# A change to a kernel

A Trainium2 kernel in Tile for eight cores. Each change is traced through the code before it is run; then its result is given, and at the end why.

## The inputs

From the reference program:

~~~python
kernel_name = 'mk_conv_attn_hybrid_d2_conv_nhwc256_r4_6891e7'
~~~

The reference program's inputs, by name, type and shape, before any split over the cores:

~~~text
x: bfloat16 [32, 16, 16, 64]
L0_conv_w_q: bfloat16 [1, 1, 64, 256]
L0_conv_w_k: bfloat16 [1, 1, 64, 256]
L0_conv_w_v: bfloat16 [1, 1, 64, 256]
L0_conv_w_local: bfloat16 [3, 3, 256, 256]
L0_conv_b_local: bfloat16 [256]
L0_conv_w_out: bfloat16 [1, 1, 256, 64]
L0_conv_b_out: bfloat16 [64]
L1_attn_gamma: bfloat16 [64]
L1_attn_beta: bfloat16 [64]
L1_attn_Wq: bfloat16 [64, 256]
L1_attn_Wk: bfloat16 [64, 256]
L1_attn_Wv: bfloat16 [64, 256]
L1_attn_Wg: bfloat16 [64, 256]
L1_attn_bg: bfloat16 [256]
L1_attn_Wo: bfloat16 [256, 64]
L1_attn_bo: bfloat16 [64]
L1_ffn_router_w: bfloat16 [8, 64]
L1_ffn_w1: bfloat16 [8, 682, 64]
L1_ffn_w2: bfloat16 [8, 64, 682]
L1_ffn_w3: bfloat16 [8, 682, 64]
~~~

## The kernel

This version passes the check below. Parts that the changes do not touch are left out, as marked.

~~~python
import concourse.bass as bass
import concourse.tile as tile
from concourse import mybir
from concourse.masks import make_identity
ALL8 = ("core_a", "core_b", "hbm")
GROUPS = [list(range(8))]
F32 = mybir.dt.float32
BF = mybir.dt.bfloat16
U32 = mybir.dt.uint32
I32 = mybir.dt.int32
U16 = mybir.dt.uint16
ACT = mybir.ActivationFunctionType
OP = mybir.AluOpType
AX = mybir.AxisListType
NE, H = 8, 682
NT = 23
NSL = 24 * 128
RND = 12582912.0
CH = [(0, 128), (128, 128), (256, 128), (384, 128), (512, 128), (640, 42)]
def input_shard_spec():
    return {"x": (ALL8, None, None, None)}
def bcast(ap, axis, n):
    a = ap.unsqueeze(axis)
    shape = list(a.shape)
    shape[axis] = n
    return a.to_broadcast(shape)
def kernel(tc, ins, outs):
    nc = tc.nc
    ins = {k: v[tuple(slice(None) for _ in v.shape)] for k, v in ins.items()}
    with tc.sbuf_pool(name="const", bufs=1) as cp, tc.sbuf_pool(name="work", bufs=1) as wp:
        _body(tc, nc, ins, outs, cp, wp)
def _body(tc, nc, ins, outs, cp, wp):
    V, S, G, T = nc.vector, nc.scalar, nc.gpsimd, nc.tensor
    ident = cp.tile([128, 128], BF, name="ident")
    G.memset(ident[:], 0.0)
    idi = G.affine_select(out=ident[:], in_=ident[:], pattern=[[-1, 128]], compare_op=OP.not_equal, fill=1.0, base=0, channel_multiplier=1)
    X = wp.tile([128, 8, 64], BF, name="X")
    nc.sync.dma_start(out=X[:].rearrange("p i c -> p (i c)"),
                      in_=ins["x"].rearrange("b h w c -> (b h w c)").rearrange("(p f) -> p f", p=128))
    wqk = cp.tile([64, 2, 256], BF, name="wqk")
    nc.sync.dma_start(out=wqk[:, 0, :], in_=ins["L0_conv_w_q"].rearrange("a b c d -> (a b c) d"))
    nc.sync.dma_start(out=wqk[:, 1, :], in_=ins["L0_conv_w_k"].rearrange("a b c d -> (a b c) d"))
    wv = cp.tile([128, 256], BF, name="wv")
# ... lines 44 to 46 left out
    wout = cp.tile([128, 2, 64], BF, name="wout")
    nc.sync.dma_start(out=wout[:], in_=ins["L0_conv_w_out"].rearrange("a b (k p) d -> p (a b k) d", p=128))
    wloc = cp.tile([128, 9, 2, 256], BF, name="wloc")
    nc.sync.dma_start(out=wloc[:], in_=ins["L0_conv_w_local"].rearrange("a b (k p) d -> p (a b) k d", p=128))
    bloc = cp.tile([128, 2], BF, name="bloc")
    vecs = cp.tile([128, 8], BF, name="vecs")
    rows = cp.tile([1, 2, 64], BF, name="rows")
    with nc.allow_non_contiguous_dma(reason="small vectors"):
# ... lines 55 to 57 left out
    with nc.allow_non_contiguous_dma(reason="small vectors"):
# ... lines 59 to 63 left out
    w1s = cp.tile([128, 4, 256], BF, name="w1s")
# ... lines 65 to 69 left out
    wo = cp.tile([128, 2, 64], BF, name="wo")
    nc.sync.dma_start(out=wo[:], in_=ins["L1_attn_Wo"].rearrange("(k p) d -> p k d", p=128))
    rw = cp.tile([8, 64], BF, name="rw")
    nc.sync.dma_start(out=rw[:], in_=ins["L1_ffn_router_w"])
    w13 = cp.tile([128, 8, 6, 2, 64], BF, name="w13")
# ... lines 75 to 80 left out
    w2n = cp.tile([128, 4, H], BF, name="w2n")
    nc.sync.dma_start(out=w2n[:], in_=ins["L1_ffn_w2"].rearrange("(q t) c h -> (t c) q h", t=2))
    pair = cp.tile([128, 64, 2], F32, name="pair")
    V.tensor_copy(out=pair[:], in_=bcast(ident[:].rearrange("p (a t) -> p a t", t=2)[:, :, 0], 2, 2))
    pair2 = cp.tile([128, 64, 2], F32, name="pair2")
    V.tensor_copy(out=pair2[:], in_=bcast(ident[:].rearrange("p (a t) -> p a t", t=2)[:, :, 1], 2, 2))
    V.tensor_tensor(out=pair[:], in0=pair[:], in1=pair2[:], op=OP.add)
    V.tensor_scalar(out=pair[:], in0=pair[:], scalar1=0.5, scalar2=None, op0=OP.mult)
    pairm = pair[:].rearrange("p a t -> p (a t)")
    sel = cp.tile([128, 8, 64], BF, name="sel")
    seli = V.tensor_tensor(out=sel[:], in0=bcast(ident[:, 0:8], 2, 64), in1=bcast(ident[:, 64:72], 2, 64), op=OP.add)
    eps_gn = cp.tile([128, 4], F32, name="eps_gn")
# ... lines 93 to 95 left out
    with tc.issue_after(seli.ins):
        for j in range(2):
            nm = wp.tile([128, 128], BF, name=f"nm{j}")
            V.memset(nm[:], 0.0)
            nms.append(nm)
    VB = wp.tile([128, 16, 4, 2, 33], BF, name="VB")
    pads = wp.tile([128, 4, 18, 18], BF, name="pads")
    cT = wp.tile([128, 8, 4, 16, 2], BF, name="cT")
    WE = cp.tile([128, 2, 3, 64], BF, name="WE")
# ... lines 105 to 112 left out
    def rsqrt(out, in_, bias, scale, tmp):
        S.activation(out=tmp, in_=in_, func=ACT.Ln, bias=bias, scale=scale)
        S.activation(out=out, in_=tmp, func=ACT.Exp, scale=-0.5)
    with tc.psum_pool(name="psA", bufs=4) as pp:
        def bank(dt=F32):
            return pp.tile([128, 512 if dt == F32 else 1024], dt, name="ps", tag="ps", bufs=3)
# ... lines 119 to 123 left out
        st = wp.tile([128, 4, 6], F32, name="st")
        mv = wp.tile([128, 4, 2], F32, name="mv")
# ... lines 126 to 129 left out
        me = wp.tile([128, 2, 4], F32, name="me")
        V.tensor_copy(out=me[:, 0, :], in_=mv[:, :, 0])
        V.tensor_tensor(out=me[:, 1, :], in0=mv[:, :, 0], in1=mv[:, :, 0], op=OP.mult)
        V.tensor_tensor(out=me[:, 1, :], in0=me[:, 1, :], in1=mv[:, :, 1], op=OP.add)
        gps = bank()
        T.matmul(out=gps[:, 0:8], lhsT=pairm, rhs=me[:].rearrange("p a b -> p (a b)"), start=True, stop=True)
        gm = wp.tile([128, 8], F32, name="gm")
        V.tensor_copy(out=gm[:], in_=gps[:, 0:8])
        gv = wp.tile([128, 4], F32, name="gv")
        V.tensor_tensor(out=gv[:], in0=gm[:, 0:4], in1=gm[:, 0:4], op=OP.mult)
        V.tensor_tensor(out=gv[:], in0=gm[:, 4:8], in1=gv[:], op=OP.subtract)
        V.tensor_scalar(out=gv[:], in0=gv[:], scalar1=0.0, scalar2=None, op0=OP.max)
        rs = wp.tile([128, 4], F32, name="rs")
        rt = wp.tile([128, 4], F32, name="rt")
        rsqrt(rs[:], gv[:], eps_gn[:, 0:1], 1.0, rt[:])
        nb = wp.tile([128, 4], F32, name="nb")
        V.scalar_tensor_tensor(out=nb[:], in0=gm[:, 0:4], scalar=-1.0, in1=rs[:], op0=OP.mult, op1=OP.mult)
        xin = xT[:].rearrange("p (i b y x) -> p b x y i", i=8, b=4, x=2)
        xw = wp.tile([128, 4, 2, 16, 8], BF, name="xw")
# ... lines 149 to 156 left out
        wT = cp.tile([32, 2, 8, 64], BF, name="wT")
# ... lines 158 to 162 left out
        S.copy(out=wT[:].rearrange("p a b c -> p (a b c)"), in_=wTp[0:32, :])
# ... lines 164 to 167 left out
        A = cp.tile([128, 256], BF, name="A")
        S.copy(out=A[:], in_=Ap[:, 0:256])
        wvT = cp.tile([128, 2, 64], BF, name="wvT")
# ... lines 171 to 173 left out
        S.copy(out=wvT[:].rearrange("p a b -> p (a b)"), in_=wvp[:, 0:128])
        GT = cp.tile([128, 9, 2, 64], BF, name="GT")
        for t0 in (0, 4, 8):
# ... lines 177 to 193 left out
        S.copy(out=WE[0:64].rearrange("p a b c -> p (a b c)"), in_=wep[0:64, 0:384])
        S.copy(out=WE[64:128, 0].rearrange("p b c -> p (b c)"), in_=wep[64:128, 0:192])
        ones = cp.tile([1, 128], BF, name="ones")
# ... lines 197 to 200 left out
        T.matmul(out=bp[:, 0:64], lhsT=ones[:], rhs=rows[:, 0, :], start=False, stop=True)
        T.matmul(out=bp[:, 64:128], lhsT=ones[:], rhs=rows[:, 1, :], start=True, stop=True)
        bias = cp.tile([128, 2, 64], F32, name="bias")
        S.copy(out=bias[:].rearrange("p a b -> p (a b)"), in_=bp[:, 0:128])
        xb = wp.tile([128, 8, 64], F32, name="xb")
        xbi = G.tensor_tensor(out=xb[:], in0=X[:], in1=bcast(bias[:, 0, :], 1, 8), op=OP.add)
        def conv(bb):
            cps = bank()
            k = 0
            for dx in range(3):
                for part, dy in enumerate((0, 2)):
                    T.matmul(out=cps[0:64, :], lhsT=WE[:, part, dx, :], rhs=pads[:, 2 * bb:2 * bb + 2, dy:dy + 16, dx:dx + 16],
                             start=(k == 0), stop=(k == 5))
                    k += 1
            for b in range(2):
                S.copy(out=cT[0:64, :, 2 * bb + b].rearrange("p x y w -> p y w x"),
                       in_=cps[0:64, b * 256:b * 256 + 256].rearrange("p (y w x) -> p y w x", w=2, x=8))
        SC = 32 ** -0.5
        OT = wp.tile([128, 2, 8, 4, 16, 2], BF, name="OT")
        wv2 = wv[:].rearrange("p (q t d) -> p t q d", q=4, t=2)
        st8 = {}
        def keys(b):
            kp = ap.tile([128, 4, 2, 128], BF, name="kp", bufs=3)
# ... lines 224 to 236 left out
        def vals(b):
            vps = [bank(), bank()]
            for wy in range(2):
                for wx in range(2):
                    r = slice(wx * 64, wx * 64 + 64)
                    for h2 in range(2):
                        T.matmul(out=vps[wx][h2 * 64:h2 * 64 + 64, wy * 128:wy * 128 + 128],
                                 lhsT=xw[r, b, wx, wy * 8:wy * 8 + 8].rearrange("p y x -> p (y x)"), rhs=wv2[r, h2], start=True, stop=True)
            for wx in range(2):
                vv = vps[wx][:, 0:256].rearrange("p (w q d) -> p w q d", w=2, q=4)
                V.tensor_copy(out=VB[0:64, b * 4 + wx * 2:b * 4 + wx * 2 + 2, :, 0, 0:32], in_=vv[0:64])
                S.copy(out=VB[64:128, b * 4 + wx * 2:b * 4 + wx * 2 + 2, :, 1, 0:32], in_=vv[64:128])
        def scores(b):
            kp = st8[b]["kp"]
            D = [pp.tile([128, 512], F32, name="D", tag="D", bufs=4) for _ in range(2)]
            for wx in range(2):
                for wy in range(2):
                    for h2 in range(2):
                        r = slice(h2 * 64, h2 * 64 + 64)
                        T.matmul(out=D[h2][wy * 64:wy * 64 + 64, wx * 256:wx * 256 + 256],
                                 lhsT=xw[r, b, wx, wy * 8:wy * 8 + 8].rearrange("p y x -> p (y x)"),
                                 rhs=kp[r, :, wx, wy * 64:wy * 64 + 64],
                                 start=(wx == 0), stop=False, skip_group_check=True)
            nm = nms[b % 2]
            for h2 in range(2):
                V.tensor_reduce(out=nm[:, h2 * 64:h2 * 64 + 8], in_=D[h2][:].rearrange("p (q j) -> p q j", j=64), axis=AX.X, op=OP.max, negate=True)
            st8[b].update(D=D, nm=nm)
        def exps(b):
            D, nm = st8[b]["D"], st8[b]["nm"]
            nmp = bank(BF)
            T.transpose(out=nmp[:, 0:128], in_=nm[:], identity=ident[:])
            nmT = ap.tile([128, 128], BF, name="nmT")
            S.copy(out=nmT[:], in_=nmp[:, 0:128])
            P = ap.tile([128, 8, 2, 64], BF, name="P")
            for h2 in range(2):
                r = slice(h2 * 64, h2 * 64 + 64)
                T.matmul(out=D[h2][:], lhsT=nmT[r], rhs=sel[r].rearrange("p a b -> p (a b)"), start=False, stop=True, skip_group_check=True)
            for h2 in range(2):
                S.activation(out=P[:, :, h2, :], in_=D[h2][:].rearrange("p (q j) -> p q j", j=64), func=ACT.Exp, scale=SC)
            st8[b]["P"] = P
        def flip(b):
            P = st8[b]["P"]
            PTp = bank(BF)
            for q in range(8):
                T.transpose(out=PTp[:, q * 128:q * 128 + 128], in_=P[:, q].rearrange("p a b -> p (a b)"), identity=ident[:])
            PT = ap.tile([128, 8, 128], BF, name="PT")
            V.tensor_copy(out=PT[:].rearrange("p a b -> p (a b)"), in_=PTp[:])
            st8[b]["PT"] = PT
        def values(b):
            PT = st8[b]["PT"]
            st8[b]["on"] = []
            for wx in range(2):
                O = bank()
                for hq in range(4):
                    for wy in range(2):
                        T.matmul(out=O[wy * 64:wy * 64 + 64, hq * 66:hq * 66 + 66], lhsT=PT[:, wx * 4 + hq, wy * 64:wy * 64 + 64],
                                 rhs=VB[:, b * 4 + wx * 2 + wy, hq].rearrange("p a b -> p (a b)"), start=True, stop=True)
                Ov = O[:, 0:264].rearrange("p (h d) -> p h d", d=33)
                R = ap.tile([128, 8], F32, name="R", bufs=4)
                V.reciprocal(out=R[:], in_=Ov[:, :, 32])
                on = ap.tile([128, 8, 32], BF, name="on", bufs=4)
                V.tensor_tensor(out=on[:], in0=Ov[:, :, 0:32], in1=bcast(R[:], 2, 32), op=OP.mult)
                st8[b]["on"].append(on)
        def merge(b):
            otp = bank(BF)
            for wx in range(2):
                for kh in range(2):
                    T.transpose(out=otp[:, kh * 256 + wx * 128:kh * 256 + wx * 128 + 128],
                                in_=st8[b]["on"][wx][:, kh * 4:kh * 4 + 4].rearrange("p a b -> p (a b)"), identity=ident[:])
            for kh in range(2):
                S.copy(out=OT[:, kh, :, b].rearrange("p x y w -> p w y x"),
                       in_=otp[:, kh * 256:kh * 256 + 256].rearrange("p (w y x) -> p w y x", w=2, y=16))
        with tc.sbuf_pool(name="att", bufs=2) as ap:
            keys(0)
            for tau in range(6):
# ... lines 312 to 328 left out
        for i in range(8):
            T.matmul(out=x1p[:, i * 64:i * 64 + 64], lhsT=cT[:, i].rearrange("p b y w -> p (b y w)"), rhs=ident[:, 0:64], start=True, stop=False)
            for kh in range(2):
                T.matmul(out=x1p[:, i * 64:i * 64 + 64], lhsT=OT[:, kh, i].rearrange("p b y w -> p (b y w)"), rhs=wout[:, kh, :],
                         start=False, stop=(kh == 1))
        x1 = wp.tile([128, 512], BF, name="x1")
        V.tensor_tensor(out=x1[:], in0=x1p[:], in1=xb[:].rearrange("p a b -> p (a b)"), op=OP.add)
        with tc.issue_after(xbi.ins):
            F16 = mybir.dt.float16
            onesq = cp.tile([128, 128], BF, name="onesq")
            G.memset(onesq[:], 1.0)
            tri = cp.tile([128, 128], BF, name="tri")
            G.affine_select(out=tri[:], in_=onesq[:], pattern=[[1, 128]], compare_op=OP.is_gt, fill=0.0, base=0, channel_multiplier=-1)
            aa = cp.tile([128, 8, 16], F32, name="aa")
            V.tensor_reduce(out=aa[:, 0, :], in_=ident[:].rearrange("p (b a) -> p a b", a=16), axis=AX.X, op=OP.add)
            V.tensor_copy(out=aa[:, 1:8, :], in_=bcast(aa[:, 0, :], 1, 7))
            mask8 = cp.tile([128, 8], F32, name="mask8")
            V.tensor_reduce(out=mask8[:], in_=ident[:].rearrange("p (b a) -> p b a", a=16), axis=AX.X, op=OP.add)
            rep16 = cp.tile([16, 8, 16], F16, name="rep16")
            V.tensor_copy(out=rep16[:], in_=bcast(ident[0:16, 0:16], 1, 8))
            iot = cp.tile([128, NSL // 16], F32, name="iot")
            G.iota(iot[:], pattern=[[1, NSL // 16]], base=0, channel_multiplier=0, allow_small_or_imprecise_dtypes=True)
            ioth = cp.tile([128, NSL // 16], F16, name="ioth")
            V.tensor_copy(out=ioth[:], in_=iot[:])
            tokid = cp.tile([128, 8], F32, name="tokid")
            G.iota(tokid[:], pattern=[[128, 8]], base=0, channel_multiplier=1, allow_small_or_imprecise_dtypes=True)
            iota128 = cp.tile([128, 8], F32, name="iota128")
            V.tensor_scalar(out=iota128[:], in0=iot[:, 0:8], scalar1=128.0, scalar2=None, op0=OP.mult)
            cexc = cp.tile([128, 8, 8], F32, name="cexc")
            V.tensor_tensor(out=cexc[:], in0=bcast(iota128[:], 2, 8), in1=bcast(iota128[:], 1, 8), op=OP.is_gt)
            V.tensor_scalar(out=cexc[:], in0=cexc[:], scalar1=128.0, scalar2=None, op0=OP.mult)
            iota = iot[:, 0:8]
            rep = cp.tile([128, 4, 128], BF, name="rep")
            for g in range(4):
                V.tensor_copy(out=rep[:, g, :].rearrange("p (l t) -> p l t", t=32),
                              in_=bcast(ident[:, g * 32:g * 32 + 32], 1, 4))
            bd = wp.tile([128, 8, 4, 32], BF, name="bd")
            G.memset(bd[:], 0.0)
            fX = wp.tile([128, 3, 1024], BF, name="fX")
            G.memset(fX[:, 0, :], 0.0)
            G.memset(fX[:, 2, :], 0.0)
            WA = cp.tile([128, 8, 384 + H], BF, name="WA")
            G.memset(WA[:, :, 320:384], 0.0)
            vecf = cp.tile([128, 8], F32, name="vecf")
            V.tensor_copy(out=vecf[:, 0:4], in_=vecs[:, 0:4])
            V.tensor_scalar(out=vecf[:, 2:4], in0=vecf[:, 2:4], scalar1=0.5, scalar2=None, op0=OP.mult)
            V.tensor_scalar(out=wo[:], in0=wo[:], scalar1=0.5, scalar2=None, op0=OP.mult)
        def up_weights(es):
            for e in es:
                ps = pp.tile([128, 1024], BF, name="wps", tag="wps", bufs=1)
                for k, (o, n) in enumerate(CH):
                    T.transpose(out=ps[:, o:o + n], in_=w13[0:n, e, k].rearrange("p a b -> p (a b)"), identity=ident[0:n, 0:n])
                S.copy(out=WA[:, e, 384:384 + H], in_=ps[:, 0:H])
        def down_weights(ks):
            for k in ks:
                o, n = CH[k]
                ps = pp.tile([128, 1024], BF, name="wps", tag="wps", bufs=1)
                for q in range(4):
                    T.transpose(out=ps[0:n, q * 128:q * 128 + 128], in_=w2n[:, q, o:o + n], identity=ident[:])
                S.copy(out=WA[0:n, :, k * 64:k * 64 + 64], in_=ps[0:n, 0:512].rearrange("p (e c) -> p e c", c=64))
        t = wp.tile([128, 8, 64], BF, name="t")
        tf = t[:].rearrange("p a b -> p (a b)")
        with tc.collective(replica_groups=GROUPS, shared_outs=[tf], sems=1) as cc:
            (recv,) = cc.sems
            inc = cc.remote_dma_broadcast_einops(tf, x1[:], remote_sem=recv, rearrange="R (b S l) f -> S (l R b) f",
                                                 sizes={"b": 4, "l": 4})
            cc.wait_inc(recv, inc, acquire=[tf])
        def layernorm(src, out, scale, bias, tag):
            st = wp.tile([128, 8, 6], F32, name="lst" + tag)
            for i in range(8):
                V.bn_stats(out=st[:, i, :], in_=src[:, i, :])
            mean = wp.tile([128, 8], F32, name="lmean" + tag)
            var = wp.tile([128, 8], F32, name="lvar" + tag)
            d = wp.tile([128, 8], F32, name="ld" + tag)
            V.tensor_tensor(out=mean[:], in0=st[:, :, 1], in1=st[:, :, 4], op=OP.add)
            V.tensor_tensor(out=d[:], in0=st[:, :, 1], in1=st[:, :, 4], op=OP.subtract)
            V.tensor_tensor(out=var[:], in0=st[:, :, 2], in1=st[:, :, 5], op=OP.add)
            V.tensor_tensor(out=d[:], in0=d[:], in1=d[:], op=OP.mult)
            V.scalar_tensor_tensor(out=var[:], in0=d[:], scalar=16.0, in1=var[:], op0=OP.mult, op1=OP.add)
            V.tensor_scalar(out=mean[:], in0=mean[:], scalar1=0.5, scalar2=None, op0=OP.mult)
            r = wp.tile([128, 8], F32, name="lr" + tag)
            tmp = wp.tile([128, 8], F32, name="lt" + tag)
            rsqrt(r[:], var[:], bias, scale / 64.0, tmp[:])
            for i in range(8):
                V.tensor_scalar(out=out[:, i, :], in0=src[:, i, :], scalar1=mean[:, i:i + 1], scalar2=r[:, i:i + 1],
                                op0=OP.subtract, op1=OP.mult)
        mh = wp.tile([128, 8, 64], BF, name="mh")
        layernorm(t, mh, 1.0 + 1e-5, eps_gn[:, 1:2], "1")
        tb = wp.tile([128, 8, 64], F32, name="tb")
        G.tensor_tensor(out=tb[:], in0=t[:], in1=bcast(bias[:, 1, :], 1, 8), op=OP.add)
        mT = wp.tile([128, 8, 4, 32], BF, name="mT")
        mTf = mT[:].rearrange("p a b c -> p (a b c)")
        mp = bank(BF)
        for i in range(8):
            for u in (0, 64):
                T.transpose(out=mp[u:u + 64, i * 128:i * 128 + 128], in_=mh[:, i, :], identity=ident[:])
        for hh in range(2):
            V.tensor_scalar(out=mTf[:, hh * 512:hh * 512 + 512], in0=mp[:, hh * 512:hh * 512 + 512], scalar1=vecf[:, 0:1], scalar2=vecf[:, 1:2], op0=OP.mult, op1=OP.add)
        qk = [wp.tile([128, 8, 256], BF, name="q1"), wp.tile([128, 8, 256], BF, name="k1")]
        for hp in range(4):
            for j in range(2):
                r = slice(j * 64, j * 64 + 64)
                ps = bank()
                for hh in range(2):
                    h = hp * 2 + hh
                    for g in range(4):
                        T.matmul(out=ps[g * 32:g * 32 + 32, hh * 256:hh * 256 + 256], lhsT=w1s[r, j, h * 32:h * 32 + 32],
                                 rhs=mT[r, :, g, :], start=True, stop=True, tile_position=(j * 64, g * 32))
                dst = qk[j][:, hp * 2:hp * 2 + 2].rearrange("p a b -> p (a b)")
                if j == 0:
                    V.tensor_copy(out=dst, in_=ps[:])
                else:
                    S.copy(out=dst, in_=ps[:])
        lg = bank()
        for kh in range(2):
# ... lines 444 to 448 left out
        lgs = wp.tile([128, 64], F32, name="lgs")
        V.tensor_copy(out=lgs[:], in_=lg[:, 0:64])
        lga = wp.tile([128, 8, 64], F32, name="lga")
        with tc.collective(replica_groups=GROUPS, shared_outs=[lga[:]], sems=1) as cc:
            (recv,) = cc.sems
            inc = cc.remote_dma_broadcast_einops(lga[:], lgs[:], remote_sem=recv, repeat="R p f -> S p R f")
            cc.wait_inc(recv, inc, acquire=[lga[:]])
        vt = wp.tile([128, 8, 256], BF, name="vt")
        for ip in range(4):
            ps = bank()
            for j in range(2):
                T.matmul(out=ps[:, j * 256:j * 256 + 256], lhsT=mTf[0:64, (2 * ip + j) * 128:(2 * ip + j) * 128 + 128], rhs=w1s[0:64, 2, :], start=True, stop=True)
            V.tensor_copy(out=vt[:, 2 * ip:2 * ip + 2].rearrange("p a b -> p (a b)"), in_=ps[:])
        gt = wp.tile([128, 2, 1024], BF, name="gt")
        for kh in range(2):
            for n in range(2):
                ps = bank()
                T.matmul(out=ps[:], lhsT=w1s[64:128, 3, kh * 128:kh * 128 + 128], rhs=mTf[64:128, n * 512:n * 512 + 512], start=True, stop=True)
                tanhi = S.activation(out=gt[:, kh, n * 512:n * 512 + 512], in_=ps[:], func=ACT.Tanh, scale=0.5, bias=vecf[:, 2 + kh:3 + kh])
        SC1 = (32 * 256) ** -0.5
        ls = wp.tile([128, 64], F32, name="ls")
        V.tensor_reduce(out=ls[:], in_=lga[:].rearrange("p r f -> p f r"), axis=AX.X, op=OP.add)
        lsv = ls[:].rearrange("p (a t) -> p a t", t=32)
        lm = wp.tile([128, 2], F32, name="lm")
        V.tensor_reduce(out=lm[:], in_=lsv, axis=AX.X, op=OP.max)
        V.tensor_tensor(out=lsv, in0=lsv, in1=bcast(lm[:], 2, 32), op=OP.subtract)
        with tc.issue_after(tanhi.ins):
            expi = S.activation(out=ls[:], in_=ls[:], func=ACT.Exp, scale=SC1)
        with tc.issue_after(expi.ins):
            S.preload_act_table_set("natural_log_exp_and_others")
        lz = wp.tile([128, 2], F32, name="lz")
        V.tensor_reduce(out=lz[:], in_=lsv, axis=AX.X, op=OP.add)
        V.reciprocal(out=lz[:], in_=lz[:])
        at = wp.tile([128, 64], BF, name="at")
        V.tensor_tensor(out=at[:].rearrange("p (a t) -> p a t", t=32), in0=lsv, in1=bcast(lz[:], 2, 32), op=OP.mult)
        atT = wp.tile([128, 64], BF, name="atT")
        V.transpose(out=atT[:], in_=at[:])
        rp = bank()
        for g in range(4):
            T.matmul(out=rp[:, g * 64:g * 64 + 64], lhsT=rep[:, g, :], rhs=atT[:], start=True, stop=True)
        rpv = rp[:, 0:256].rearrange("p (g k s) -> p k g s", g=4, k=2)
        bdv = bd[:].rearrange("p (k g) l s -> p k g l s", k=2)
        for g in range(4):
            r = slice(g * 32, g * 32 + 32)
            if g % 2 == 0:
                V.tensor_copy(out=bdv[r, :, :, g, :], in_=rpv[r])
            else:
                S.copy(out=bdv[r, :, :, g, :], in_=rpv[r])
        og = wp.tile([128, 2, 1024], BF, name="og")
        for n in range(2):
            for kh in range(2):
                ps = bank()
                for ii in range(4):
                    i = n * 4 + ii
                    for h4 in range(4):
                        h = kh * 4 + h4
                        T.matmul(out=ps[h4 * 32:h4 * 32 + 32, ii * 128:ii * 128 + 128], lhsT=vt[:, i, h * 32:h * 32 + 32],
                                 rhs=bd[:, h].rearrange("p a b -> p (a b)"), start=True, stop=True)
                V.scalar_tensor_tensor(out=og[:, kh, n * 512:n * 512 + 512], in0=gt[:, kh, n * 512:n * 512 + 512], scalar=1.0,
                                       in1=ps[:], op0=OP.add, op1=OP.mult)
        x2p = bank()
        for i in range(8):
            for kh in range(2):
                T.matmul(out=x2p[:, i * 64:i * 64 + 64], lhsT=og[:, kh, i * 128:i * 128 + 128], rhs=wo[:, kh, :], start=(kh == 0), stop=(kh == 1))
        x2 = wp.tile([128, 8, 64], F32, name="x2")
        V.tensor_tensor(out=x2[:].rearrange("p a b -> p (a b)"), in0=x2p[:], in1=tb[:].rearrange("p a b -> p (a b)"), op=OP.add)
        fh = wp.tile([128, 8, 64], BF, name="fh")
        layernorm(x2, fh, 1.0, eps_gn[:, 0:1], "2")
        fT = fX[:, 1, :]
        fp = bank(BF)
        for i in range(8):
            for u in (0, 64):
                T.transpose(out=fp[u:u + 64, i * 128:i * 128 + 128], in_=fh[:, i, :], identity=ident[:])
        V.tensor_copy(out=fT, in_=fp[:])
        rwp = bank(BF)
        T.transpose(out=rwp[0:64, 0:8], in_=rw[:], identity=ident[0:8, 0:8])
        rwT = cp.tile([64, 8], BF, name="rwT")
        S.copy(out=rwT[:], in_=rwp[0:64, 0:8])
        lp = bank()
        for i in range(8):
            T.matmul(out=lp[:, i * 8:i * 8 + 8], lhsT=fX[0:64, 1, i * 128:i * 128 + 128], rhs=rwT[:], start=True, stop=True)
        rl = wp.tile([128, 8, 8], F32, name="rl")
        V.tensor_copy(out=rl[:].rearrange("p a b -> p (a b)"), in_=lp[:, 0:64])
        srt = wp.tile([128, 8, 8], F32, name="srt")
        idx = wp.tile([128, 8, 8], U32, name="idx")
        for i in range(8):
            V.max(out=srt[:, i, :], in_=rl[:, i, :])
            V.max_index(out=idx[:, i, :], in_max=srt[:, i, :], in_values=rl[:, i, :])
        idf = wp.tile([128, 8, 2], F32, name="idf")
        V.tensor_copy(out=idf[:], in_=idx[:, :, 0:2])
        ze = wp.tile([128, 8, 8], F32, name="ze")
        V.tensor_tensor(out=ze[:], in0=srt[:], in1=bcast(srt[:, :, 0], 2, 8), op=OP.subtract)
        zei = S.activation(out=ze[:], in_=ze[:], func=ACT.Exp)
        with tc.issue_after(zei.ins):
            S.preload_act_table_set("silu_and_others")
        zs = wp.tile([128, 8], F32, name="zs")
        V.tensor_reduce(out=zs[:], in_=ze[:], axis=AX.X, op=OP.add)
        z2 = wp.tile([128, 8], F32, name="z2")
        V.tensor_tensor(out=z2[:], in0=ze[:, :, 0], in1=ze[:, :, 1], op=OP.add)
        V.scalar_tensor_tensor(out=z2[:], in0=zs[:], scalar=1e-9, in1=z2[:], op0=OP.mult, op1=OP.add)
        V.reciprocal(out=z2[:], in_=z2[:])
        gk = wp.tile([128, 8, 2], F32, name="gk")
        V.tensor_tensor(out=gk[:], in0=ze[:, :, 0:2], in1=bcast(z2[:], 2, 2), op=OP.mult)
        oh = wp.tile([128, 2, 8, 8], F32, name="oh")
        V.tensor_tensor(out=oh[:], in0=bcast(bcast(iota, 1, 8), 1, 2), in1=bcast(idf[:].rearrange("p i k -> p k i"), 3, 8), op=OP.is_equal)
        M = wp.tile([128, 72], BF, name="M")
        V.memset(M[:, 64:72], 0.0)
        V.tensor_tensor(out=M[:, 0:64].rearrange("p (i e) -> p i e", e=8), in0=oh[:, 0], in1=oh[:, 1], op=OP.add)
        pfx = bank()
        T.matmul(out=pfx[:, 0:72], lhsT=tri[:], rhs=M[:], start=True, stop=False)
        for d in range(1, 9):
            T.matmul(out=pfx[:, 8 * d:72], lhsT=onesq[:], rhs=M[:, 0:72 - 8 * d], start=False, stop=(d == 8))
        gtc = wp.tile([128, 8, 8], F32, name="gtc")
        V.tensor_tensor(out=gtc[:], in0=bcast(pfx[:, 64:72], 2, 8), in1=bcast(iota128[:], 1, 8), op=OP.is_gt)
        tl = wp.tile([128, 8], F32, name="tl")
        V.tensor_reduce(out=tl[:], in_=gtc[:], axis=AX.X, op=OP.add)
        cum = wp.tile([128, 8, 8], F32, name="cum")
        V.tensor_tensor(out=cum[:], in0=cexc[:], in1=bcast(tl[:], 1, 8), op=OP.mult)
        base = wp.tile([128, 8], F32, name="base")
        V.tensor_reduce(out=base[:], in_=cum[:], axis=AX.X, op=OP.add)
        sl = wp.tile([128, 8, 8], F32, name="sl")
        V.tensor_tensor(out=sl[:], in0=pfx[:, 0:64].rearrange("p (i e) -> p i e", e=8), in1=bcast(base[:], 1, 8), op=OP.add)
        ete = wp.tile([1, 24, 8], F32, name="ete")
        bse = wp.tile([1, 8], F32, name="bse")
        V.tensor_scalar(out=bse[:], in0=base[0:1, :], scalar1=1.0 / 128.0, scalar2=None, op0=OP.mult)
        V.tensor_tensor(out=ete[:], in0=bcast(iot[0:1, 0:24], 2, 8), in1=bcast(bse[:], 1, 24), op=OP.is_ge)
        etf = wp.tile([1, 24], F32, name="etf")
        V.tensor_reduce(out=etf[:], in_=ete[:], axis=AX.X, op=OP.add)
        eti = wp.tile([1, 24], I32, name="eti")
        V.tensor_scalar(out=eti[:], in0=etf[:], scalar1=1.0, scalar2=None, op0=OP.subtract)
        ohs = wp.tile([128, 2, 8, 8], F32, name="ohs")
        V.tensor_tensor(out=ohs[:], in0=oh[:], in1=bcast(sl[:], 1, 2), op=OP.mult)
        slk = wp.tile([128, 2, 8], F32, name="slk")
        V.tensor_reduce(out=slk[:], in_=ohs[:], axis=AX.X, op=OP.add)
        sa = wp.tile([128, 2, 8], F32, name="sa")
        sb = wp.tile([128, 2, 8], F32, name="sb")
        V.tensor_scalar(out=sb[:], in0=slk[:], scalar1=1.0 / 16.0, scalar2=-15.0 / 32.0, op0=OP.mult, op1=OP.add)
        V.tensor_scalar(out=sb[:], in0=sb[:], scalar1=RND, scalar2=RND, op0=OP.add, op1=OP.subtract)
        V.scalar_tensor_tensor(out=sa[:], in0=sb[:], scalar=-16.0, in1=slk[:], op0=OP.mult, op1=OP.add)
        Ah = wp.tile([128, 16, 16], F16, name="Ah")
        V.tensor_tensor(out=Ah[:], in0=bcast(iot[:, 0:16], 1, 16), in1=bcast(sa[:].rearrange("p k i -> p (k i)"), 2, 16), op=OP.is_equal)
        Bh = wp.tile([128, 16, NSL // 16], F16, name="Bh")
        invp = bank()
        for j in range(16):
            k, i = j // 8, j % 8
            V.tensor_scalar(out=Bh[:, j, :], in0=ioth[:], scalar1=sb[:, k, i:i + 1], scalar2=tokid[:, i:i + 1], op0=OP.is_equal, op1=OP.mult)
            T.matmul(out=invp[0:16, 0:NSL // 16], lhsT=Ah[:, j, :], rhs=Bh[:, j, :], start=(j == 0), stop=(j == 15))
        invs = wp.tile([16, NSL // 16], F16, name="invs")
        V.tensor_copy(out=invs[:], in_=invp[0:16, 0:NSL // 16])
        invr = bank()
        T.matmul(out=invr[:, 0:NSL // 16], lhsT=rep16[:].rearrange("p g a -> p (g a)"), rhs=invs[:], start=True, stop=True)
        idxd = wp.tile([128, NSL // 16], U16, name="idxd")
        V.tensor_copy(out=idxd[:], in_=invr[:, 0:NSL // 16])
        Rm = wp.tile([128, 2, 8, 8], F32, name="Rm")
        V.tensor_tensor(out=Rm[:], in0=bcast(slk[:], 3, 8), in1=bcast(bcast(mask8[:], 1, 8), 1, 2), op=OP.mult)
        rip = bank()
        aaf = aa[:].rearrange("p g a -> p (g a)")
        for k in range(2):
            T.matmul(out=rip[k * 64:k * 64 + 64, 0:64], lhsT=aaf[:, 0:64], rhs=Rm[:, k].rearrange("p i b -> p (i b)"), start=True, stop=True)
        idxr = wp.tile([128, 68], U16, name="idxr")
        V.memset(idxr[:, 64:68], 0)
        V.tensor_copy(out=idxr[:, 0:64], in_=rip[:, 0:64])
        up_weights(range(8))
        down_weights(range(6))
    NB = 5
    wbs = []
    for j in range(NB):
        wb = wp.tile([128, 1152], BF, name=f"wb{j}")
        G.memset(wb[:, 384 + H:], 0.0)
        wbs.append(wb)
    YP = 3072
    Z = wp.tile([128, YP + 2 * NSL], BF, name="Z")
    G.memset(Z[:, 0:YP], 0.0)
    G.memset(Z[:, YP + NT * 128:], 0.0)
    xs = wp.tile([128, 8, 384], BF, name="xs")
    res = wp.tile([128, 8, 64], BF, name="res")
    with tc.psum_pool(name="psB", bufs=3) as pp, tc.sbuf_pool(name="ffn", bufs=3) as fpool:
        wds = []
        def load(t):
            wb = wbs[t % NB]
            r = nc.sync.value_load(eti[0:1, t:t + 1], min_val=0, max_val=7)
            nc.sync.dma_start(out=wb[:, 0:384 + H], in_=WA[:, bass.ds(r, 1), :].rearrange("p o f -> p (o f)"))
        for t in range(NB):
            load(t)
        def prep(t):
            if t % 3 == 0:
                c = t // 3
                G.indirect_copy(xs[:, c, :], fT, idxd[:, c * 24:c * 24 + 24], i_know_this_is_slow=True)
            wd = fpool.tile([128, 6, 2, 64], BF, name="wd", bufs=4)
            G.tensor_copy(out=wd[:], in_=bcast(wbs[t % NB][:, 0:384].rearrange("p (k c) -> p k c", c=64), 2, 2))
            wds.append(wd)
        chunks = [(t, k) for t in range(NT) for k in range(6)]
        units = [chunks[j:j + 4] for j in range(0, len(chunks), 4)]
        ys = {}
        hhs = {}
        def up(u):
            h1 = pp.tile([128, 512], F32, name="h1", tag="h1")
            h3 = pp.tile([128, 512], F32, name="h3", tag="h3")
            for j, (t, k) in enumerate(units[u]):
                if k == 0:
                    prep(t)
                wb = wbs[t % NB]
                o = 384 + k * 128
                x0 = xs[:, t // 3, (t % 3) * 128:(t % 3) * 128 + 128]
                T.matmul(out=h1[:, j * 128:j * 128 + 128], lhsT=wb[0:64, o:o + 128], rhs=x0[0:64], start=True, stop=True)
                T.matmul(out=h3[:, j * 128:j * 128 + 128], lhsT=wb[64:128, o:o + 128], rhs=x0[64:128], start=True, stop=True)
                if k == 5 and t + NB < NT:
                    load(t + NB)
            n = len(units[u]) * 128
            sg = fpool.tile([128, 512], BF, name="sg")
            S.activation(out=sg[:, 0:n], in_=h1[:, 0:n], func=ACT.Silu)
            hh = fpool.tile([128, 512], BF, name="hh", bufs=4)
            V.tensor_tensor(out=hh[:, 0:n], in0=sg[:, 0:n], in1=h3[:, 0:n], op=OP.mult)
            hhs[u] = hh
        def down(u):
            for j, (t, k) in enumerate(units[u]):
                if t % 2 == 0 and k == 0:
                    ys["a"] = pp.tile([128, 256], F32, name="ya", tag="ya", bufs=1)
                    ys["b"] = pp.tile([128, 256], F32, name="yb", tag="yb", bufs=1)
                cs = slice((t % 2) * 128, (t % 2) * 128 + 128)
                wd = wds[t][:, k].rearrange("p a c -> p (a c)")
                T.matmul(out=ys["a"][:, cs], lhsT=wd[0:64], rhs=hhs[u][0:64, j * 128:j * 128 + 128], start=(k == 0), stop=(k == 5))
                if k < 5:
                    T.matmul(out=ys["b"][:, cs], lhsT=wd[64:128], rhs=hhs[u][64:128, j * 128:j * 128 + 128], start=(k == 0), stop=(k == 4))
                if k == 5 and (t % 2 == 1 or t == NT - 1):
                    t0 = t - t % 2
                    n = (t - t0 + 1) * 128
                    yc = fpool.tile([128, 256], F32, name="yc")
                    S.copy(out=yc[:, 0:n], in_=ys["a"][:, 0:n])
                    V.tensor_tensor(out=Z[:, YP + t0 * 128:YP + t0 * 128 + n], in0=yc[:, 0:n], in1=ys["b"][:, 0:n], op=OP.add)
        for u in range(len(units) + 2):
            if u < len(units):
                up(u)
            if u >= 2:
                down(u - 2)
    with tc.psum_pool(name="psC", bufs=2) as pp:
        for n in range(2):
            yg = wp.tile([128, 516], BF, name=f"yg{n}")
            G.indirect_copy(yg[:], Z[:, YP:YP + NSL], idxr[:, n * 32:n * 32 + 33], i_know_this_is_slow=True)
            yt = pp.tile([128, 4, 2, 64], BF, name="yt", tag="yt")
            for ii in range(4):
                i = n * 4 + ii
                T.transpose(out=yt[:, ii].rearrange("p k c -> p (k c)"), in_=yg[:, ii * 128:ii * 128 + 128], identity=ident[:])
                V.scalar_tensor_tensor(out=x2[:, i, :], in0=yt[:, ii, 0, :], scalar=gk[:, i, 0:1], in1=x2[:, i, :], op0=OP.mult, op1=OP.add)
                V.scalar_tensor_tensor(out=res[:, i, :], in0=yt[:, ii, 1, :], scalar=gk[:, i, 1:2], in1=x2[:, i, :], op0=OP.mult, op1=OP.add)
    full = wp.tile([128, 8, 512], BF, name="full")
    with tc.collective(replica_groups=GROUPS, shared_outs=[full[:]], sems=1) as cc:
        (recv,) = cc.sems
        inc = cc.remote_dma_broadcast_einops(full[:], res[:].rearrange("p a b -> p (a b)"), remote_sem=recv, repeat="R p f -> S p R f")
        cc.wait_inc(recv, inc, acquire=[full[:]])
    ovl = outs[0].rearrange("s h w c -> s (h w c)").rearrange("s (R l f) -> l s R f", R=8, l=4)
    for l in range(4):
        eng = (nc.sync, nc.scalar)[l % 2]
        eng.dma_start(out=ovl[l], in_=full[l * 32:l * 32 + 32])
~~~

## The check

Each version is built for the chip and then run in the instruction-level simulator with its race detector on. The run must end, and the outputs must be finite and agree with the reference within bounds. A version can fail by a data race, a semaphore race, a deadlock, NaN or inf, wrong values, a read of memory that it has not written, or a refusal by the build. The simulator fills memory that was never written with NaN and refuses most reads of bytes that still belong to an earlier tile. Tile gives a tile its slot at its first write; tiles of one tag take their slots in the order in which the code first writes them, while other ready work may be reordered; a deadlock over slots is found when the kernel is built.

## Change 1, to the kernel above

~~~diff
--- before.py
+++ after.py
@@ -339,9 +339,6 @@
             G.memset(onesq[:], 1.0)
             tri = cp.tile([128, 128], BF, name="tri")
             G.affine_select(out=tri[:], in_=onesq[:], pattern=[[1, 128]], compare_op=OP.is_gt, fill=0.0, base=0, channel_multiplier=-1)
-            aa = cp.tile([128, 8, 16], F32, name="aa")
-            V.tensor_reduce(out=aa[:, 0, :], in_=ident[:].rearrange("p (b a) -> p a b", a=16), axis=AX.X, op=OP.add)
-            V.tensor_copy(out=aa[:, 1:8, :], in_=bcast(aa[:, 0, :], 1, 7))
             mask8 = cp.tile([128, 8], F32, name="mask8")
             V.tensor_reduce(out=mask8[:], in_=ident[:].rearrange("p (b a) -> p b a", a=16), axis=AX.X, op=OP.add)
             rep16 = cp.tile([16, 8, 16], F16, name="rep16")
@@ -350,8 +347,8 @@
             G.iota(iot[:], pattern=[[1, NSL // 16]], base=0, channel_multiplier=0, allow_small_or_imprecise_dtypes=True)
             ioth = cp.tile([128, NSL // 16], F16, name="ioth")
             V.tensor_copy(out=ioth[:], in_=iot[:])
-            tokid = cp.tile([128, 8], F32, name="tokid")
-            G.iota(tokid[:], pattern=[[128, 8]], base=0, channel_multiplier=1, allow_small_or_imprecise_dtypes=True)
+            tokid = cp.tile([128, 2, 8], F32, name="tokid")
+            G.iota(tokid[:], pattern=[[1024, 2], [1, 8]], base=1, channel_multiplier=8, allow_small_or_imprecise_dtypes=True)
             iota128 = cp.tile([128, 8], F32, name="iota128")
             V.tensor_scalar(out=iota128[:], in0=iot[:, 0:8], scalar1=128.0, scalar2=None, op0=OP.mult)
             cexc = cp.tile([128, 8, 8], F32, name="cexc")
@@ -519,14 +516,17 @@
         for i in range(8):
             for u in (0, 64):
                 T.transpose(out=fp[u:u + 64, i * 128:i * 128 + 128], in_=fh[:, i, :], identity=ident[:])
-        V.tensor_copy(out=fT, in_=fp[:])
+        fpv = fp[:].rearrange("c (i p) -> c p i", i=8)
+        fTv = fT.rearrange("c (p i) -> c p i", i=8)
+        V.tensor_copy(out=fTv[:, 0:64], in_=fpv[:, 0:64])
+        S.copy(out=fTv[:, 64:128], in_=fpv[:, 64:128])
         rwp = bank(BF)
         T.transpose(out=rwp[0:64, 0:8], in_=rw[:], identity=ident[0:8, 0:8])
         rwT = cp.tile([64, 8], BF, name="rwT")
         S.copy(out=rwT[:], in_=rwp[0:64, 0:8])
         lp = bank()
         for i in range(8):
-            T.matmul(out=lp[:, i * 8:i * 8 + 8], lhsT=fX[0:64, 1, i * 128:i * 128 + 128], rhs=rwT[:], start=True, stop=True)
+            T.matmul(out=lp[:, i * 8:i * 8 + 8], lhsT=fX[0:64, 1, bass.ds(i, 128, step=8)], rhs=rwT[:], start=True, stop=True)
         rl = wp.tile([128, 8, 8], F32, name="rl")
         V.tensor_copy(out=rl[:].rearrange("p a b -> p (a b)"), in_=lp[:, 0:64])
         srt = wp.tile([128, 8, 8], F32, name="srt")
@@ -591,23 +591,24 @@
         invp = bank()
         for j in range(16):
             k, i = j // 8, j % 8
-            V.tensor_scalar(out=Bh[:, j, :], in0=ioth[:], scalar1=sb[:, k, i:i + 1], scalar2=tokid[:, i:i + 1], op0=OP.is_equal, op1=OP.mult)
+            V.tensor_scalar(out=Bh[:, j, :], in0=ioth[:], scalar1=sb[:, k, i:i + 1], scalar2=tokid[:, k, i:i + 1], op0=OP.is_equal, op1=OP.mult)
             T.matmul(out=invp[0:16, 0:NSL // 16], lhsT=Ah[:, j, :], rhs=Bh[:, j, :], start=(j == 0), stop=(j == 15))
         invs = wp.tile([16, NSL // 16], F16, name="invs")
         V.tensor_copy(out=invs[:], in_=invp[0:16, 0:NSL // 16])
         invr = bank()
         T.matmul(out=invr[:, 0:NSL // 16], lhsT=rep16[:].rearrange("p g a -> p (g a)"), rhs=invs[:], start=True, stop=True)
         idxd = wp.tile([128, NSL // 16], U16, name="idxd")
-        V.tensor_copy(out=idxd[:], in_=invr[:, 0:NSL // 16])
-        Rm = wp.tile([128, 2, 8, 8], F32, name="Rm")
-        V.tensor_tensor(out=Rm[:], in0=bcast(slk[:], 3, 8), in1=bcast(bcast(mask8[:], 1, 8), 1, 2), op=OP.mult)
-        rip = bank()
-        aaf = aa[:].rearrange("p g a -> p (g a)")
-        for k in range(2):
-            T.matmul(out=rip[k * 64:k * 64 + 64, 0:64], lhsT=aaf[:, 0:64], rhs=Rm[:, k].rearrange("p i b -> p (i b)"), start=True, stop=True)
-        idxr = wp.tile([128, 68], U16, name="idxr")
-        V.memset(idxr[:, 64:68], 0)
-        V.tensor_copy(out=idxr[:, 0:64], in_=rip[:, 0:64])
+        invi = wp.tile([128, NSL // 16], U16, name="invi")
+        V.tensor_scalar(out=invi[:], in0=invr[:, 0:NSL // 16], scalar1=1.0, scalar2=None, op0=OP.subtract)
+        V.tensor_scalar(out=idxd[:], in0=invi[:], scalar1=1023, scalar2=None, op0=OP.bitwise_and)
+        dsm = wp.tile([128, 24, 8], F32, name="dsm")
+        V.tensor_tensor(out=dsm[:], in0=invr[:, 0:NSL // 16].rearrange("p (t g) -> p t g", g=8), in1=bcast(mask8[:], 1, 24), op=OP.mult)
+        dsf = wp.tile([128, 24], F32, name="dsf")
+        V.tensor_reduce(out=dsf[:], in_=dsm[:], axis=AX.X, op=OP.add)
+        dsz = wp.tile([128, 24], F32, name="dsz")
+        V.tensor_scalar(out=dsz[:], in0=dsf[:], scalar1=0.0, scalar2=5000.0, op0=OP.is_equal, op1=OP.mult)
+        dst = wp.tile([128, 24], I32, name="dst")
+        V.scalar_tensor_tensor(out=dst[:], in0=dsf[:], scalar=-1.0, in1=dsz[:], op0=OP.add, op1=OP.add)
         up_weights(range(8))
         down_weights(range(6))
     NB = 5
@@ -616,14 +617,11 @@
         wb = wp.tile([128, 1152], BF, name=f"wb{j}")
         G.memset(wb[:, 384 + H:], 0.0)
         wbs.append(wb)
-    YP = 3072
-    Z = wp.tile([128, YP + 2 * NSL], BF, name="Z")
-    G.memset(Z[:, 0:YP], 0.0)
-    G.memset(Z[:, YP + NT * 128:], 0.0)
+    Y2 = tc.dram_tile([2048, 64], BF, name="Y2")
     xs = wp.tile([128, 8, 384], BF, name="xs")
     res = wp.tile([128, 8, 64], BF, name="res")
     with tc.psum_pool(name="psB", bufs=3) as pp, tc.sbuf_pool(name="ffn", bufs=3) as fpool:
-        wds = []
+        scs = []
         def load(t):
             wb = wbs[t % NB]
             r = nc.sync.value_load(eti[0:1, t:t + 1], min_val=0, max_val=7)
@@ -634,9 +632,6 @@
             if t % 3 == 0:
                 c = t // 3
                 G.indirect_copy(xs[:, c, :], fT, idxd[:, c * 24:c * 24 + 24], i_know_this_is_slow=True)
-            wd = fpool.tile([128, 6, 2, 64], BF, name="wd", bufs=4)
-            G.tensor_copy(out=wd[:], in_=bcast(wbs[t % NB][:, 0:384].rearrange("p (k c) -> p k c", c=64), 2, 2))
-            wds.append(wd)
         chunks = [(t, k) for t in range(NT) for k in range(6)]
         units = [chunks[j:j + 4] for j in range(0, len(chunks), 4)]
         ys = {}
@@ -652,8 +647,6 @@
                 x0 = xs[:, t // 3, (t % 3) * 128:(t % 3) * 128 + 128]
                 T.matmul(out=h1[:, j * 128:j * 128 + 128], lhsT=wb[0:64, o:o + 128], rhs=x0[0:64], start=True, stop=True)
                 T.matmul(out=h3[:, j * 128:j * 128 + 128], lhsT=wb[64:128, o:o + 128], rhs=x0[64:128], start=True, stop=True)
-                if k == 5 and t + NB < NT:
-                    load(t + NB)
             n = len(units[u]) * 128
             sg = fpool.tile([128, 512], BF, name="sg")
             S.activation(out=sg[:, 0:n], in_=h1[:, 0:n], func=ACT.Silu)
@@ -663,34 +656,44 @@
         def down(u):
             for j, (t, k) in enumerate(units[u]):
                 if t % 2 == 0 and k == 0:
-                    ys["a"] = pp.tile([128, 256], F32, name="ya", tag="ya", bufs=1)
-                    ys["b"] = pp.tile([128, 256], F32, name="yb", tag="yb", bufs=1)
-                cs = slice((t % 2) * 128, (t % 2) * 128 + 128)
-                wd = wds[t][:, k].rearrange("p a c -> p (a c)")
-                T.matmul(out=ys["a"][:, cs], lhsT=wd[0:64], rhs=hhs[u][0:64, j * 128:j * 128 + 128], start=(k == 0), stop=(k == 5))
+                    ys["a"] = pp.tile([128, 128], F32, name="ya", tag="ya", bufs=1)
+                    ys["b"] = pp.tile([128, 128], F32, name="yb", tag="yb", bufs=1)
+                cs = slice((t % 2) * 64, (t % 2) * 64 + 64)
+                w2 = wbs[t % NB][:, k * 64:k * 64 + 64]
+                hc = hhs[u][:, j * 128:j * 128 + 128]
+                T.matmul(out=ys["a"][:, cs], lhsT=hc[0:64], rhs=w2[0:64], start=(k == 0), stop=(k == 5))
                 if k < 5:
-                    T.matmul(out=ys["b"][:, cs], lhsT=wd[64:128], rhs=hhs[u][64:128, j * 128:j * 128 + 128], start=(k == 0), stop=(k == 4))
+                    T.matmul(out=ys["b"][:, cs], lhsT=hc[64:128], rhs=w2[64:128], start=(k == 0), stop=(k == 4))
+                if k == 5 and t + NB < NT:
+                    load(t + NB)
                 if k == 5 and (t % 2 == 1 or t == NT - 1):
                     t0 = t - t % 2
-                    n = (t - t0 + 1) * 128
-                    yc = fpool.tile([128, 256], F32, name="yc")
+                    n = (t - t0 + 1) * 64
+                    yc = fpool.tile([128, 128], F32, name="yc")
                     S.copy(out=yc[:, 0:n], in_=ys["a"][:, 0:n])
-                    V.tensor_tensor(out=Z[:, YP + t0 * 128:YP + t0 * 128 + n], in0=yc[:, 0:n], in1=ys["b"][:, 0:n], op=OP.add)
+                    yo = fpool.tile([128, 128], BF, name="yo", bufs=6)
+                    V.tensor_tensor(out=yo[:, 0:n], in0=yc[:, 0:n], in1=ys["b"][:, 0:n], op=OP.add)
+                    for q in range(t0, t + 1):
+                        sc = G.indirect_dma_start(out=Y2[:, :], out_offset=bass.IndirectOffsetOnAxis(ap=dst[:, q:q + 1], axis=0),
+                                                  in_=yo[:, (q - t0) * 64:(q - t0) * 64 + 64], in_offset=None,
+                                                  bounds_check=2047, oob_is_err=False)
+                        for o in scs:
+                            tc.declare_no_dep(sc.ins, o, reason="slots write rows of their own")
+                        scs.append(sc.ins)
         for u in range(len(units) + 2):
             if u < len(units):
                 up(u)
             if u >= 2:
                 down(u - 2)
-    with tc.psum_pool(name="psC", bufs=2) as pp:
-        for n in range(2):
-            yg = wp.tile([128, 516], BF, name=f"yg{n}")
-            G.indirect_copy(yg[:], Z[:, YP:YP + NSL], idxr[:, n * 32:n * 32 + 33], i_know_this_is_slow=True)
-            yt = pp.tile([128, 4, 2, 64], BF, name="yt", tag="yt")
-            for ii in range(4):
-                i = n * 4 + ii
-                T.transpose(out=yt[:, ii].rearrange("p k c -> p (k c)"), in_=yg[:, ii * 128:ii * 128 + 128], identity=ident[:])
-                V.scalar_tensor_tensor(out=x2[:, i, :], in0=yt[:, ii, 0, :], scalar=gk[:, i, 0:1], in1=x2[:, i, :], op0=OP.mult, op1=OP.add)
-                V.scalar_tensor_tensor(out=res[:, i, :], in0=yt[:, ii, 1, :], scalar=gk[:, i, 1:2], in1=x2[:, i, :], op0=OP.mult, op1=OP.add)
+    yr = wp.tile([128, 2, 8, 64], BF, name="yr")
+    y2v = Y2[:, :].rearrange("(k p i) c -> k p (i c)", k=2, p=128)
+    for k, eng in enumerate((nc.sync, nc.scalar)):
+        eng.dma_start(out=yr[:, k].rearrange("p i c -> p (i c)"), in_=y2v[k])
+    yt = wp.tile([128, 2, 8, 64], F32, name="yt")
+    G.tensor_tensor(out=yt[:, 0], in0=yr[:, 0], in1=bcast(gk[:, :, 0], 2, 64), op=OP.mult)
+    V.tensor_tensor(out=yt[:, 1], in0=yr[:, 1], in1=bcast(gk[:, :, 1], 2, 64), op=OP.mult)
+    V.tensor_tensor(out=yt[:, 1], in0=yt[:, 1], in1=x2[:], op=OP.add)
+    V.tensor_tensor(out=res[:], in0=yt[:, 0], in1=yt[:, 1], op=OP.add)
     full = wp.tile([128, 8, 512], BF, name="full")
     with tc.collective(replica_groups=GROUPS, shared_outs=[full[:]], sems=1) as cc:
         (recv,) = cc.sems
~~~

### Trace

1. The hunks, in order.
   - `aa` is removed. `tokid` becomes [128,2,8] with base 1, channel step 8 and a k step of 1024.
   - `fT` is written in a permuted column order, half by V and half by S. The router matmul reads with `bass.ds(i, 128, step=8)`.
   - `Rm`, `rip` and `idxr` go. `invi`, a masked `idxd`, `dsm`, `dsf`, `dsz` and `dst` (I32 [128,24]) come.
   - `Z` goes, and a DRAM tile `Y2` [2048,64] comes.
   - `wd` goes. `load(t + NB)` moves from `up` to `down`.
   - In `down` the operands swap, `ya`/`yb` shrink to [128,128], `yo` (bufs=6) is new, and each slot tile is scattered with `declare_no_dep` between scatters.
   - The tail reads `Y2` into `yr` by two DMAs and combines it with `gk` and `x2`.

2. Is `aa` still read anywhere? Its printed reader was `aaf`, removed with it. Lines 444 to 448 are left out and sit in the logits block; they are not guessed at. `mask8`, `rep16` and `ioth` are still created.

3. Token numbering. `tokid[p,k,i]` = 1 + 1024k + 8p + i. First value: p=0, k=0, i=0 gives 1. Middle: p=64, k=1, i=3 gives 1+1024+512+3 = 1540. Last: 1+1024+1016+7 = 2048. `Bh` and `invs` are F16. Are these values exact there? An 11-bit significand holds every integer up to 2048, so the last value is exactly at the limit and still fits. Each slot receives at most one nonzero product, and PSUM sums in fp32.

4. Does the column order of `fT` match? `fpv` reads column i*128+p, and `fTv[c,p,i]` is column 8p+i. V takes p 0..63 and S takes 64..127, so all 1024 columns are written on 128 partitions. Both engines read one PSUM bank. The Trainium skill's PSUM page says two engines may not access one bank and quadrant together; here the framework orders same-bank pairs of different engines in one tensor, so this is covered. The router read i + 8m ends at 7+1016 = 1023, inside the row. A nominal slice stop of 1031 passes the row end, but no addressed element does. The output row of matmul i is p, token 8p+i, stored in `lp` columns i*8.., which matches `rl[p,i,:]`.

5. Gather indices. A filled slot gives `invr` = 1..2048, and minus one gives 0..2047. Masking by 1023 gives 8p+i. An empty slot gives -1 into U16. Whether that conversion saturates (0) or wraps (65535), the mask yields 0 or 1023, both legal columns holding finite data. The bitwise operation has U16 input and output and an integer immediate 1023. In raw-bit mode the immediate is a bit pattern, and an int is what is handed over.

6. Scatter indices. `rep16` makes `invr[p,s]` = `invs[p%16,s]`. Slot t*128+p has s = 8t + p//16. `dsm` views 192 columns as (24,8) and multiplies by `mask8[p,g]`, which is 1 only at g = p//16. The reduction therefore picks exactly slot t*128+p. Filled: `dsf`-1+0 = 0..2047. Empty: 0-1+5000 = 4999, above `bounds_check=2047` with `oob_is_err=False`, so it is skipped. `dsm` has one PSUM input and `mask8` in SBUF, which is legal on V.

7. Is every row of `Y2` written before the read? There are 2048 pairs (k, token), each with its own slot. The eight experts need at most 16+7 = 23 tiles, and NT = 23, scattered for q = 0..22. Pairs t0 = 0, 2, .., 20 send two tiles each, and t0 = 22 sends one from `yo[:,0:64]`. All rows are written once, and no in-bounds index repeats within a DMA or across them.

8. Down matmul. `hc[0:64]` is [64 hidden, 128 tokens] and `w2[0:64]` is [64 hidden, 64 channels], so the output is [128,64]. Both operands start at partition 0 for `a` and at 64 for `b`. For k=5, 42 rows of real weight sit in `WA`, and rows 42..63 of columns 320:384 are zeros from the memset. The corresponding `hh` rows come from `wb` columns beyond 384+682 = 1066, memset to zero. The `b` half of chunk 5 would be hidden rows 704 and up, none of which exist, hence `k < 5`.

9. Accumulation bits. Tile t even uses columns 0:64 and t odd 64:128 of one bank. `start` of the odd tile at k=0 clears the bank's bits. Is the even group still open? Its k=5 matmul precedes in program order, and TensorE matmuls complete in order, so its data is finished and untouched. PSUM in psB: h1 3 + h3 3 + ya 1 + yb 1 = 8 banks.

10. Moved load. `wbs[t%5]` is now read by `down(t)`, and `load(t+5)` follows the last of those reads. Is it emitted before `up` needs tile t+5? For t=0, (0,5) is in unit 1, whose `down` comes at iteration 3; (5,0) is chunk 30, in unit 7. For t=10, (10,5) is chunk 65, unit 16, iteration 18, while (15,0) is chunk 90, unit 22. For t=17, chunk 107 is unit 26, iteration 28, while (22,0) is chunk 132, unit 33. Each load comes first, with no cycle: the load waits on `down(t)`, which depends on `up(t)` but not on `up(t+5)`.

11. Ring uses. `hh` for units u-2..u needs three of four slots. `yo` has six slots, and reuse waits for the scatter that reads it. The last unit has two chunks, (22,4) and (22,5), and `down` reads only their 256 columns.

12. Could the scatters race? The dependency is lifted only between scatters. Their rows are disjoint by step 7, and skipped rows write nothing. Could the tail read start before an earlier scatter lands? The skill's DMA page says that DMAs on one queue are not completion-ordered, so the read must come after all 23 have landed. The lifted pairs do not include the two reads of `y2v`, and RAW tracking applies to them. If the tracker kept only the newest whole-tensor writer, older scatters would be uncovered. The printed code does not show that behaviour, so this remains the main residual risk.

13. Tail. `y2v[k][p]` holds rows 1024k+8p+i, so `yr[p,k,i]` is token (p,i), choice k. `gk[:, :, k]` broadcast over 64 channels matches. G multiplies SBUF operands only. V adds `x2`, and `res` = y0·g0 + y1·g1 + x2, the old sum. All 128 partitions start at 0, so no quadrant issue arises. `res` is fully written before the broadcast.

14. Space: `Z`, about 18 KiB per partition, and the `wd` ring go; `yr`, `yt`, `yo` and small tiles add less.

15. Weighing: index maps, zero padding, accumulation and buffer reuse all close. The riskiest new access is the read of `y2v` after scatters freed from mutual order. `for o in scs: tc.declare_no_dep(sc.ins, o, ...)` names scatters only, but that alone does not close it. A pass is expected, with a data race as the second possibility.

Verdict before the run: it passes the check (chance of passing: 80 in 100).

### Result

The version passed the check.

## Why change 1 passed

A near version was refused by the build:

~~~text
AssertionError: tensor_scalar: the bit-vector op pair op0=bitwise_and, op1=bypass needs in0 and out of the same dtype, got in0 dt.int32 and out dt.uint16 (the compiler back end: "TSP bitVec op cannot do cast, so input/output dtype must match")
~~~

From that version to this one:

~~~diff
--- before.py
+++ after.py
@@ -516,6 +516,9 @@
         for i in range(8):
             for u in (0, 64):
-                T.transpose(out=fp[u:u + 64, bass.ds(i, 128, step=8)], in_=fh[:, i, :], identity=ident[:])
-        V.tensor_copy(out=fT, in_=fp[:])
+                T.transpose(out=fp[u:u + 64, i * 128:i * 128 + 128], in_=fh[:, i, :], identity=ident[:])
+        fpv = fp[:].rearrange("c (i p) -> c p i", i=8)
+        fTv = fT.rearrange("c (p i) -> c p i", i=8)
+        V.tensor_copy(out=fTv[:, 0:64], in_=fpv[:, 0:64])
+        S.copy(out=fTv[:, 64:128], in_=fpv[:, 64:128])
         rwp = bank(BF)
         T.transpose(out=rwp[0:64, 0:8], in_=rw[:], identity=ident[0:8, 0:8])
@@ -596,5 +599,5 @@
         T.matmul(out=invr[:, 0:NSL // 16], lhsT=rep16[:].rearrange("p g a -> p (g a)"), rhs=invs[:], start=True, stop=True)
         idxd = wp.tile([128, NSL // 16], U16, name="idxd")
-        invi = wp.tile([128, NSL // 16], I32, name="invi")
+        invi = wp.tile([128, NSL // 16], U16, name="invi")
         V.tensor_scalar(out=invi[:], in0=invr[:, 0:NSL // 16], scalar1=1.0, scalar2=None, op0=OP.subtract)
         V.tensor_scalar(out=idxd[:], in0=invi[:], scalar1=1023, scalar2=None, op0=OP.bitwise_and)
~~~

The near version broke at the masking of the gather indices. `invr` is F32 in PSUM, and `idxd` must be U16.

The passing version does it in two instructions. The subtraction is arithmetic, so it may cast, and it writes `invi` as U16. `bitwise_and` with 1023 then goes from U16 `invi` to U16 `idxd`, with no cast. The near version declared `invi = wp.tile([128, NSL // 16], I32, name="invi")` and kept the same mask line. The build refused exactly that: in0 `dt.int32`, out `dt.uint16`. The other hunk, which replaces the stepped output of `T.transpose` by a contiguous one and permutes in the copies, has no part in this message, and no run shown tests it alone.

The deciding rule comes from the message: a bit-vector `tensor_scalar` cannot cast, so in0 and out share a dtype. The Trainium skill's page on DVE scalar operands and raw-bit mode fits it: in bit-vector mode the converters pass raw bits.

U16 also suffices for the values. Filled slots hold 1 to 2048, hence 0 to 2047 after the subtraction. An empty slot's -1 gives column 0 if it saturates or 1023 if it wraps, both inside `fT`. Which of the two happens is not run separately. `dst` does not pass through `invi`, so an empty slot still reaches 4999 and is skipped by `bounds_check=2047`.

On a chip. No chip run of this version is shown, and a pass in the simulator leaves that open.

The trace in hindsight. The forecast was right. Step 5 decided the place the near version failed: it recorded "U16 input and output" for the bitwise operation, though it never stated that the two must match. Steps 3, 6, 7, 8 and 10 recount correctly: 2048 as last token number, 4999 for empty slots, 16+7 = 23 tiles, 704 as first hidden row of the `b` half of chunk 5, load for tile 22 at iteration 28 before unit 33. Step 12's doubt about a tracker keeping only the newest writer was a guess; in this build the detector reported no race between the scatters and the `y2v` reads. Step 2 left lines 444 to 448 unseen, and the build's acceptance shows they do not need `aa`.

To carry over. When a change adds a bitwise `tensor_scalar`, compare the dtypes of in0 and out, and put any needed cast in a separate arithmetic instruction before it.
